# A change to a kernel

A Trainium2 kernel in raw Bass. Each change is traced through the code before it is run; then its result is given, and at the end why.

## The inputs

From the reference program:

~~~python
kernel_name = 'mk_decoder_postln_d2_seqx_r4_93d3ae'
~~~

The reference program's inputs, by name, type and shape:

~~~text
x: float32 [4, 512, 256]
ctx_1024: float32 [4, 512, 256]
mask_BxSxS2_bk1: bool [4, 512, 512]
L0_attn_fwd_in_proj_w: float32 [1024, 256]
L0_attn_fwd_conv_w: float32 [512, 4]
L0_attn_fwd_conv_b: float32 [512]
L0_attn_fwd_x_proj_w: float32 [48, 512]
L0_attn_fwd_dt_proj_w: float32 [512, 16]
L0_attn_fwd_dt_proj_b: float32 [512]
L0_attn_fwd_A_log: float32 [512, 16]
L0_attn_fwd_D: float32 [512]
L0_attn_fwd_out_proj_w: float32 [256, 512]
L0_attn_bwd_in_proj_w: float32 [1024, 256]
L0_attn_bwd_conv_w: float32 [512, 4]
L0_attn_bwd_conv_b: float32 [512]
L0_attn_bwd_x_proj_w: float32 [48, 512]
L0_attn_bwd_dt_proj_w: float32 [512, 16]
L0_attn_bwd_dt_proj_b: float32 [512]
L0_attn_bwd_A_log: float32 [512, 16]
L0_attn_bwd_D: float32 [512]
L0_attn_bwd_out_proj_w: float32 [256, 512]
L0_attn_ln_gamma: float32 [256]
L0_attn_ln_beta: float32 [256]
L0_xattn_w_q: float32 [16, 256, 64]
L0_xattn_w_k: float32 [16, 256, 64]
L0_xattn_w_v: float32 [16, 256, 64]
L0_xattn_w_o: float32 [1024, 256]
L0_xattn_b_o: float32 [256]
L0_xattn_gamma: float32 [256]
L0_xattn_beta: float32 [256]
L0_ffn_shared_up: float32 [1, 256, 1024]
L0_ffn_shared_down: float32 [1, 1024, 256]
L0_ffn_routed_up: float32 [8, 256, 1024]
L0_ffn_routed_down: float32 [8, 1024, 256]
L0_ffn_router_w: float32 [256, 8]
L1_attn_Wq: float32 [256, 256]
L1_attn_bq: float32 [256]
L1_attn_Wk: float32 [256, 256]
L1_attn_bk: float32 [256]
L1_attn_Wv: float32 [256, 256]
L1_attn_bv: float32 [256]
L1_attn_Wo: float32 [256, 256]
L1_attn_bo: float32 [256]
L1_attn_Wq_lsr: float32 [16, 16, 32]
L1_attn_Wk_lsr: float32 [16, 16, 32]
L1_xattn_W_Q: float32 [16, 256, 16]
L1_xattn_W_K: float32 [16, 256, 16]
L1_xattn_W_V: float32 [16, 256, 16]
L1_xattn_g_w: float32 [256, 256]
L1_xattn_g_b: float32 [256]
L1_xattn_out_w: float32 [256, 256]
L1_xattn_out_b: float32 [256]
L1_ffn_t_emb: float32 [4, 256]
L1_ffn_sw1: float32 [256, 512]
L1_ffn_sb1: float32 [512]
L1_ffn_sw3: float32 [256, 512]
L1_ffn_sb3: float32 [512]
L1_ffn_sw2: float32 [512, 256]
L1_ffn_sb2: float32 [256]
L1_ffn_w1: float32 [8, 256, 256]
L1_ffn_b1: float32 [8, 256]
L1_ffn_w2: float32 [8, 256, 256]
L1_ffn_b2: float32 [8, 256]
~~~

## The kernel

This version passes the check below. Parts that the changes do not touch are left out, as marked.

~~~python
from contextlib import ExitStack
import concourse.bass as bass
import numpy as np
from concourse import mybir
F32 = mybir.dt.float32
U8 = mybir.dt.uint8
ALU = mybir.AluOpType
ACT = mybir.ActivationFunctionType
AX_X = mybir.AxisListType.X
P = 128
NB, L, D = 4, 512, 256
TOK = NB * L
NT = TOK // P
LT = L // P
# ... lines 15 to 18 left out
TILES = 39
def mamba_stage(nc, d, yo_dram, bc_dram):
    with ExitStack() as ctx:
        sb = lambda name, shape, dt=F32: ctx.enter_context(nc.sbuf_tensor("m_" + name, shape, dt))
        ps = lambda name, shape: ctx.enter_context(nc.psum_tensor("m_" + name, shape, F32))
        sem = lambda name: nc.alloc_semaphore("m_" + name)
        NU = 2 * NB
        NP = 2
        NG = NS // NP
# ... lines 28 to 31 left out
        xT = sb("xT", [P, KD, L])
# ... lines 33 to 36 left out
        ident = sb("ident", [P, P])
# ... lines 38 to 82 left out
        numbers = {}
# ... lines 84 to 447 left out
def norm_stage(nc, name, x, xT, ident_dram, first=None, out=None):
    with ExitStack() as ctx:
        sb = lambda n, shape, dt=F32: ctx.enter_context(nc.sbuf_tensor(name + n, shape, dt))
        used = []
        def sem(n):
            used.append(nc.alloc_semaphore(name + n))
            return used[-1]
        ident = sb("ident", [P, P])
        eps = sb("eps", [P, 1])
        stat = sb("stat", [P, LT, 6])
# ... lines 458 to 460 left out
            yo = sb("yo", [P, NT, D])
            gb = sb("gb", [P, 2, D])
        psT = ctx.enter_context(nc.psum_tensor(name + "psT", [P, 2, KD, L], F32))
        loaded = sem("loaded")
        step = sem("step")
        var_ready = sem("var_ready")
        std_ready = sem("std_ready")
        normed = sem("normed")
        turned = sem("turned")
# ... lines 470 to 474 left out
        with nc.Block() as block:
# ... lines 476 to 492 left out
            def _(dve):
                dve.wait_ge(loaded, 16 * LOADS)
                steps = [0]
                def link(ins):
                    steps[0] += 1
                    ins.then_inc(step, 1)
                    dve.wait_ge(step, steps[0])
                def norm(rows, n, last):
# ... lines 501 to 506 left out
                    for t in range(LT):
                        ins = dve.tensor_scalar(rows[:, t, :], rows[:, t, :], mv[:, n % 2, t, 0:1],
# ... lines 509 to 538 left out
            if out is None:
                @block.tensor
                def _(pe):
                    pe.wait_ge(loaded, 16 * LOADS)
                    for b in range(NB):
# ... lines 544 to 546 left out
                        for k in range(KD):
                            for t in range(LT):
                                mm = pe.transpose(psT[:, b % 2, k, t * P:(t + 1) * P],
                                                  x[:, LT * b + t, k * P:(k + 1) * P], ident[:])
# ... lines 551 to 559 stand in the diff
        sb = lambda name, shape, dt=F32: ctx.enter_context(nc.sbuf_tensor("c_" + name, shape, dt))
        ps = lambda name, shape: ctx.enter_context(nc.psum_tensor("c_" + name, shape, F32))
        used = []
        def sem(name):
            used.append(nc.alloc_semaphore("c_" + name))
            return used[-1]
        ident = sb("ident", [P, P])
        wq = sb("wq", [P, KD, NH * HD])
        wk = sb("wk", [P, KD, NH * HD])
# ... lines 569 to 602 stand in the diff
        v_loaded = sem("v_loaded")
        res_loaded = sem("res_loaded")
        mask_loaded = sem("mask_loaded")
        blank_ready = sem("blank_ready")
        blanked = sem("blanked")
        bias_ready = sem("bias_ready")
        first_full = sem("first_full")
        first_act = sem("first_act")
        first_dve = sem("first_dve")
        s_full = sem("s_full")
        s_read = sem("s_read")
        max_ready = sem("max_ready")
# ... lines 615 to 622 stand in the diff
        x_free = sem("x_free")
        res_ready = sem("res_ready")
        step = sem("step")
        var_ready = sem("var_ready")
        std_ready = sem("std_ready")
        added = sem("added")
        yo_loaded = sem("yo_loaded")
        x_loaded = [sem(f"x_loaded{n}") for n in range(2)]
        gb_loaded = sem("gb_loaded")
        yo_added = sem("yo_added")
        n_var = sem("n_var")
        n_root = sem("n_root")
        before_ready = sem("before_ready")
        behind_ready = sem("behind_ready")
# ... lines 637 to 650 stand in the diff
            b, u = divmod(n, UNITS)
            if 1 <= b < NB and u in BEHIND:
# ... lines 653 to 660 left out
        for use in [("yo", 0), ("x", 0)]:
# ... lines 662 to 671 left out
        def kept_by_act(i):
            return sum(on_act(n) for n in range(i + 1))
        def kept_by_dve(i):
            return i + 1 - kept_by_act(i)
        with nc.Block() as block:
            @block.sync
            def _(sp):
                rows_of = lambda a: a.rearrange("(b t p) c -> b p t c", p=P, t=LT)
                sp.dma_start(yo[:], rows_of(yo_dram)[0]).then_inc(yo_loaded, 16)
                sp.dma_start(ctxT[:, 0], d["ctxT"][:, :, 0:L]).then_inc(ctx_loaded[0], 16)
                sp.dma_start(wk[:], d["wk"]).then_inc(loaded[0], 16)
                sp.dma_start(gb[:], d["gb"].partition_broadcast(P)).then_inc(gb_loaded, 16)
                sp.dma_start(x[:, 0:LT, :], rows_of(d["x"])[0]).then_inc(x_loaded[0], 16)
                sp.dma_start(wv[:], d["wv"]).then_inc(v_loaded, 16)
                sp.dma_start(ident[:], d["ident"]).then_inc(loaded[1], 16)
                sp.dma_start(wq[:], d["wq"]).then_inc(loaded[1], 16)
                sp.dma_start(mask[:], d["mask"].rearrange("b (t p) k -> b p t k", p=P)[0]).then_inc(mask_loaded, 16)
                for b in range(1, NB):
# ... lines 690 to 722 stand in the diff
                        pool.wait_ge(res_loaded, 16 * (n // UNITS) + 16)
                        if n < UNITS:
                            pool.wait_ge(blanked, 16)
# ... lines 726 to 728 left out
            def _(pe):
                def project(out, b, what, m):
                    src = ctxT[:, b % 2]
                    for k in range(KD):
                        if what == "k":
                            w, r = wk[:, k, m * P:(m + 1) * P], src[:, k, :]
                        elif what == "q":
                            w, r = wq[:, k, m * P:(m + 1) * P], xT[:, k, b * L:(b + 1) * L]
                        else:
                            w, r = src[:, k, m % LT * P:(m % LT + 1) * P], wv[:, k, m // LT * L:(m // LT + 1) * L]
                        mm = pe.matmul(out, w, r, start=(k == 0), stop=(k == KD - 1))
                    return mm
                def first(i):
# ... lines 742 to 785 stand in the diff
                        mm = pe.transpose(bank[:, t * P:(t + 1) * P], x[:, b * LT + t, k * P:(k + 1) * P], ident[:])
                    return mm
                def extra(n):
                    b, u = divmod(n, UNITS)
                    r = numbers[n]
                    if r >= 1:
                        pe.wait_ge(x_free, r)
# ... lines 793 to 808 left out
                    else:
                        pe.wait_ge(ctx_loaded[(b + 1) % 2], 16 * ((b + 1) // 2 + 1))
                        mm = project(psX[:], b + 1, *AHEAD[u])
                    mm.then_inc(x_full, 1)
                def needed(n):
                    b, u = divmod(n, UNITS)
                    if b == 0:
                        if n == 0:
                            pe.wait_ge(first_act, kept_by_act(len(FIRST) - 1))
# ... lines 818 to 831 stand in the diff
                    needed(n)
                    scores(n)
                for n in range(TOTAL + 8):
                    b, u = divmod(n, UNITS)
# ... lines 836 to 886 stand in the diff
                def keep_extra(n):
                    b, u = divmod(n, UNITS)
                    if b >= 1 and u in OUT:
                        return
                    if u in BEFORE or u in AFTER:
                        to, k = (b + 1, BEFORE[u]) if u in BEFORE else (b - 1, AFTER[u])
                        act.wait_ge(x_full, numbers[n] + 1)
                        act.copy(xT[:, k, to * L:(to + 1) * L], psX[:]).then_inc(x_free, 1)
# ... lines 895 to 913 stand in the diff
                    keep_first(i)
                norm_root("x", 0)
# ... lines 916 to 921 left out
                scale(0)
# ... lines 923 to 930 stand in the diff
                        softmax(n + 2)
                    if LT <= n < TOTAL + LT and n % LT == LT - 1:
# ... lines 933 to 947 left out
            def _(dve):
                copy = lambda dst, src, scale: dve.tensor_scalar(dst, src, scale, None, ALU.mult)
                def make_bias(b):
                    dve.wait_ge(mask_loaded, 16 * b + 16)
                    if b >= 1:
                        dve.wait_ge(s_read, 2 * UNITS * b)
                    dve.tensor_scalar(bias[:], mask[:], MASKED, None, ALU.mult).then_inc(bias_ready, 1)
                def row_max(n):
                    b, u = divmod(n, UNITS)
                    t = u % LT
# ... lines 958 to 984 stand in the diff
                        t = OUT[u]
                        dve.wait_ge(x_full, numbers[n] + 1)
                        if t == 0:
                            dve.wait_ge(res_ready, b)
# ... lines 989 to 1001 stand in the diff
                    ins.then_inc(step, 1)
                    dve.wait_ge(step, steps[0])
                def statistics(b):
                    for t in range(LT):
                        link(dve.bn_stats(stat[:, t, :], res[:, t, :]))
# ... lines 1007 to 1013 stand in the diff
                    link(dve.reciprocal(std[:], std[:]))
# ... lines 1015 to 1017 left out
                def scale(b):
# ... lines 1019 to 1021 left out
                def add_to_x(b):
                    xs = x[:, LT * b:LT * (b + 1), :]
                    link(dve.tensor_tensor(xs, xs, res[:], ALU.add))
# ... lines 1025 to 1034 stand in the diff
                    for t in range(LT):
                        link(dve.tensor_scalar(rows[:, t, :], rows[:, t, :], n_mv[:, t, 0:1], n_std[:, t:t + 1],
                                               ALU.subtract, ALU.mult))
                    if done:
                        dve.nop().then_inc(done, 1)
                batch = lambda b: x[:, LT * b:LT * (b + 1), :]
                def yo_stats(b):
                    dve.wait_ge(yo_loaded, 16 * (b + 1))
# ... lines 1043 to 1050 left out
                def yo_add(b):
# ... lines 1052 to 1056 left out
                    dve.nop().then_inc(yo_added, 1)
# ... lines 1058 to 1068 left out
                for part in before_parts.values():
                    part(0)
                dve.wait_ge(loaded[2], 32)
# ... lines 1072 to 1078 stand in the diff
                for n in range(TOTAL + 8):
                    b, u = divmod(n, UNITS)
                    if n + 2 < TOTAL:
                        if (n + 2) % UNITS == 0:
                            make_bias((n + 2) // UNITS)
                        row_max(n + 2)
# ... lines 1085 to 1091 stand in the diff
                        before_parts[u](b + 1)
                    if b >= 1 and u in norm_parts and n < TOTAL:
# ... lines 1094 to 1102 left out
def moe_stage(nc, d, x, xT, xs_dram, y_dram):
    NR, F = 8, 1024
    NF = F // P
    NC = 2 * NT
    CH = NT // 2
    EARLY = 5
    with ExitStack() as ctx:
        sb = lambda name, shape, dt=F32: ctx.enter_context(nc.sbuf_tensor("e_" + name, shape, dt))
        ps = lambda name, shape: ctx.enter_context(nc.psum_tensor("e_" + name, shape, F32))
        used = []
        def sem(name):
            used.append(nc.alloc_semaphore("e_" + name))
            return used[-1]
        ident = sb("ident", [P, P])
        before = sb("before", [P, 2, P])
# ... lines 1118 to 1128 left out
        eps = sb("eps", [P, 1])
        stat = sb("stat", [P, LT, 6])
# ... lines 1131 to 1179 left out
        t_full = sem("t_full")
# ... lines 1181 to 1189 left out
        turned = sem("turned")
# ... lines 1191 to 1284 left out
                def turn_x(i):
                    pe.wait_ge(xs_loaded[i % 4], 16 * (i // 4 + 1))
                    if i == 0:
                        pe.wait_ge(added, EARLY)
                    else:
                        pe.wait_ge(xsT_ready, i)
                    for k in range(KD):
                        mm = pe.transpose(psE[:, 3, k * P:(k + 1) * P], xs[:, i % 4, k * P:(k + 1) * P], ident[:])
                    mm.then_inc(xs_full, 1)
# ... lines 1294 to 1397 left out
                def link(ins):
                    count[0] += 1
                    ins.then_inc(step, 1)
                    dve.wait_ge(step, count[0])
# ... lines 1402 to 1507 left out
def causal_attention_stage(nc, d, x, xT, nxt):
    NH, HD, RANK, SLOT = 16, 16, 32, 32
    NG, QH = 4, 4
    NM = NH // QH
    UNITS = NH // 2 * LT
    TOTAL = NB * UNITS
    with ExitStack() as ctx:
        sb = lambda name, shape, dt=F32: ctx.enter_context(nc.sbuf_tensor("a_" + name, shape, dt))
        ps = lambda name, shape: ctx.enter_context(nc.psum_tensor("a_" + name, shape, F32))
        sem = lambda name: nc.alloc_semaphore("a_" + name)
        ident = sb("ident", [P, P])
# ... lines 1519 to 1522 left out
        rows = sb("rows", [P, 2, D])
# ... lines 1524 to 1528 left out
        pr = sb("pr", [P, 3, 2, L])
        nmx = sb("nmx", [P, 4, 2])
        pT = sb("pT", [P, 2, QH, 13, P])
        oE = sb("oE", [P, 2, L])
        share = sb("share", [P, LT * QH])
        shareB = sb("shareB", [P, LT, P])
        oT = sb("oT", [P, NG, L])
        eps = sb("eps", [P, 1])
        stat = sb("stat", [P, LT, 6])
        mv = sb("mv", [P, LT, 2])
        rstd = sb("rstd", [P, LT])
        psS = ps("psS", [P, 4, L])
        psT = ps("psT", [P, 2, L])
        psO = ps("psO", [P, L])
        psX = ps("psX", [P, L])
# ... lines 1544 to 1549 left out
        t_full = sem("t_full")
        t_act = sem("t_act")
        t_dve = sem("t_dve")
        attended = sem("attended")
        o_copied = sem("o_copied")
        x_full = sem("x_full")
        x_free = sem("x_free")
        share_ready = sem("share_ready")
# ... lines 1558 to 1569 left out
        PROJ = [("qk", 0), ("qk", 2), ("qkl", 0), ("qkl", NM), ("v", 0), ("v", 1), ("qkl", 1), ("qkl", NM + 1),
                ("qk", 1), ("qk", 3), ("qkl", 2), ("qkl", NM + 2), ("qkl", 3), ("qkl", NM + 3)]
        NPROJ = len(PROJ)
# ... lines 1573 to 1576 left out
        numbers = {}
        at = NPROJ
# ... lines 1579 to 1649 left out
                def turn(n):
                    pe.wait_ge(p_ready, 2 * (n + 1))
                    first, last = item(n)
                    for m in range(first, last):
                        if m >= 2:
                            pe.wait_ge((t_dve, t_act)[m % 2], m // 2)
                        for at, (i, k) in enumerate(blocks(n % LT, m % PER_PAIR)):
                            mm = pe.transpose(psT[:, m % 2, at * P:(at + 1) * P], pr[:, n % 3, i, k * P:(k + 1) * P], ident[:])
                        mm.then_inc(t_full, 1)
                def attend(q, k):
                    if k == 0:
                        pe.wait_ge(t_dve, 6 * (q + 1))
                        pe.wait_ge(t_act, 6 * (q + 1))
                        if q >= 1:
                            pe.wait_ge(o_copied, q)
                    b, g = divmod(q, NG)
                    for i in range(QH):
                        mm = pe.matmul(psO[SLOT * i:SLOT * (i + 1), k * P:L], v[:, b % 2, k, QH * g + i, :],
                                       pT[:, q % 2, i, 4 * k:3 * k + LT, :].rearrange("p t c -> p (t c)"), start=(k == 0), stop=(k == LT - 1),
                                       skip_group_check=True)
                    if k == LT - 1:
                        mm.then_inc(attended, 1)
# ... lines 1672 to 1691 left out
                def turn_x(b, k, bank):
                    if k == 0:
                        pe.wait_ge(normed, LT * (b + 1))
                    for t in range(LT):
                        mm = pe.transpose(bank[:, t * P:(t + 1) * P], x[:, LT * b + t, k * P:(k + 1) * P], ident[:])
                    return mm
# ... lines 1698 to 1739 left out
                def keep_proj(b, i, number):
                    what, m = PROJ[i]
                    if what == "v":
                        return
                    act.wait_ge(x_full, number + 1)
                    if what == "qk":
                        a, t = divmod(m, KD)
                        act.activation(qk[:, a, t, :], psX[:], ACT.Identity, bias=cols[:, a, t:t + 1]).then_inc(x_free, 1)
                    else:
                        a, t = divmod(m, NM)
                        act.activation(qkl[:, b % 2, a, t, :], psX[:], ACT.Identity,
                                       scale=RANK ** -0.5 if a == 0 else 1.0).then_inc(x_free, 1)
# ... lines 1752 to 1814 left out
                def keep_proj(b, i, number):
                    what, m = PROJ[i]
                    if what != "v":
                        return
                    dve.wait_ge(x_full, number + 1)
                    if b >= 2 and m == 0:
                        dve.wait_ge(attended, NG * (b - 1))
                    dve.tensor_tensor(v[:, b % 2, 2 * m:2 * m + 2, :, 0:HD],
                                      psX[:].rearrange("p (t h e) -> p t h e", t=2, e=HD),
                                      rows[:, 0, :].rearrange("p (h e) -> p h e", e=HD).unsqueeze(1).broadcast_to([P, 2, NH, HD]),
                                      ALU.add).then_inc(x_free, 1)
# ... lines 1826 to 1872 left out
                def link(ins):
                    steps[0] += 1
                    ins.then_inc(step, 1)
                    dve.wait_ge(step, steps[0])
# ... lines 1877 to 1918 left out
        sb = lambda name, shape: ctx.enter_context(nc.sbuf_tensor("r_" + name, shape, F32))
        self.ident = sb("ident", [P, P])
        self.w = {n: sb(n, [P, KD, D]) for n in ("rv", "rk", "rq", "rg", "ro")}
        self.rows = sb("rows", [P, 2, D])
# ... lines 1923 to 1936 left out
def retention_stage(nc, d, x, xT, mine, nxt):
    NH, HD, PAD = 16, 16, 32
    HM = P // PAD
    NM = NH // HM
    with ExitStack() as ctx:
        sb = lambda name, shape, dt=F32: ctx.enter_context(nc.sbuf_tensor("r_" + name, shape, dt))
        ps = lambda name, shape: ctx.enter_context(nc.psum_tensor("r_" + name, shape, F32))
        used = []
        def sem(name):
            used.append(nc.alloc_semaphore("r_" + name))
            return used[-1]
        ident, w, rows = mine.ident, mine.w, mine.rows
# ... lines 1949 to 1951 left out
        eps = sb("eps", [P, 1])
        v = sb("v", [P, 2, LT, NH, PAD])
        part = sb("part", [P, 2, 2, 2, D])
# ... lines 1955 to 1965 left out
        stat = sb("stat", [P, LT, 6])
# ... lines 1967 to 1969 left out
        psS = ps("psS", [P, 4, L])
        psO = ps("psO", [P, L])
        psC = ps("psC", [P, L])
        table_loaded = [sem(f"table_loaded{a}") for a in range(2)]
        blank = sem("blank")
# ... lines 1975 to 1989 left out
        attended = sem("attended")
        o_kept = sem("o_kept")
# ... lines 1992 to 1995 left out
        var_ready = sem("var_ready")
# ... lines 1997 to 2065 left out
                def project(b, n):
                    what, g = divmod(n, 2)
                    if n == 0:
                        pe.wait_ge(cb_loaded[b % 2], 16 * (b // 2 + 1))
                        pe.wait_ge(loaded[0], 64)
                    use = 4 * b + n // 2
                    if use >= 1:
                        pe.wait_ge(a_free[n % 2], use)
                    src = cb[:, b % 2] if what < 2 else xT[:, :, b * L:(b + 1) * L]
                    for t in range(2):
                        for k in range(KD):
                            mm = pe.matmul(psA[:, n % 2, t * D:(t + 1) * D], src[:, k, (2 * g + t) * P:(2 * g + t + 1) * P],
                                           w[("rv", "rk", "rq", "rg")[what]][:, k, :], start=(k == 0), stop=(k == KD - 1))
                    mm.then_inc(a_full, 1)
# ... lines 2080 to 2089 left out
                def turn(b, n):
                    a, m = divmod(n, NM)
                    bank, full = s_bank("turn", b, n)
                    if m == 0:
                        pe.wait_ge(rot_ready, 4 * b + 2 * a + 2)
                    for t in range(LT):
                        mm = pe.transpose(bank[:, t * P:(t + 1) * P], pad[:, a, t, HM * m:HM * (m + 1), :].rearrange("p h e -> p (h e)"),
                                          ident[:])
                    mm.then_inc(full, 1)
# ... lines 2099 to 2166 left out
                def turn_x(b):
                    pe.wait_ge(normed, b + 1)
                    for k in range(KD):
                        bank, full = s_bank("x", b, k)
                        for t in range(LT):
                            mm = pe.transpose(bank[:, t * P:(t + 1) * P], x[:, b * LT + t, k * P:(k + 1) * P], ident[:])
                        mm.then_inc(full, 1)
# ... lines 2174 to 2200 left out
                def keep_turned(b, n):
                    src, free = from_s("turn", b, n)
                    act.copy(padT[:, n // NM, n % NM, :], src).then_inc(padT_ready, 1)
                    act.wait_ge(padT_ready, 8 * b + n + 1)
                    act.nop().then_inc(free, 1)
# ... lines 2206 to 2280 left out
                def link(ins):
                    steps[0] += 1
                    ins.then_inc(step, 1)
                    dve.wait_ge(step, steps[0])
# ... lines 2285 to 2399 left out
        sb = lambda name, shape: ctx.enter_context(nc.sbuf_tensor("h_" + name, shape, F32))
# ... lines 2401 to 2411 left out
def hashed_moe_stage(nc, d, x, xT, x_dram, out, mine):
    NC, HS, HR = 8, 512, 256
    NI = TOK // NC
    MS, MR = HS // P, HR // P
    EXPERTS = [((11 * r) % NC, (11 * r + 7919) % NC) for r in range(NC)]
    with ExitStack() as ctx:
        sb = lambda name, shape, dt=F32: ctx.enter_context(nc.sbuf_tensor("h_" + name, shape, dt))
        ps = lambda name, shape: ctx.enter_context(nc.psum_tensor("h_" + name, shape, F32))
        sem = lambda name: nc.alloc_semaphore("h_" + name)
        s1, s3, s2, w1, cols, w_loaded = mine.s1, mine.s3, mine.s2, mine.w1, mine.cols, mine.loaded
        w2 = sb("w2", [P, NC, MR, D])
        rows = sb("rows", [P, 1 + NC, D])
        shift = sb("shift", [P, NC, D])
        eps = sb("eps", [P, 1])
# ... lines 2426 to 2429 left out
        stat = sb("stat", [P, 2 * NC, 6])
# ... lines 2431 to 2448 left out
        var_ready = sem("var_ready")
# ... lines 2450 to 2456 left out
        with nc.Block() as block:
# ... lines 2458 to 2534 left out
            def _(act):
                act.wait_ge(w_loaded[0], 48)
                for r in range(NC):
# ... lines 2538 to 2545 left out
                    for e in range(2):
                        act.wait_ge(up_full, r * UPS + MS + e + 1)
                        for m in range(MR):
                            at = 2 * MS + EXPERTS[r][e] * MR + m
                            act.activation(hr[:, r % 2, e, m, :], up_bank(r, MS + e)[:, m, :], ACT.Gelu,
                                           bias=cols[:, at:at + 1]).then_inc(hr_ready, 1)
# ... lines 2552 to 2555 left out
            def _(dve):
# ... lines 2557 to 2564 left out
                def add(r):
# ... lines 2566 to 2577 left out
                    for g in range(2):
                        dve.wait_ge(stats, 2 * r + g + 1)
                        dve.bn_aggr(mv[:, 2 * r + g, :], stat[:, 2 * r + g, :]).then_inc(var_ready, 1)
# ... lines 2581 to 2586 left out
                dve.reciprocal(rstd[:], rstd[:]).then_inc(inverted, 1)
# ... lines 2588 to 2590 left out
                                      ALU.subtract, ALU.mult).then_inc(normed, 1)
def decoder_kernel(nc, d, out):
# ... lines 2593 to 2604 stand in the diff
            causal_attention_stage(nc, d, x, xT, ahead)
            last = HashedLoads(nc, ctx)
# ... lines 2607 to 2632 left out
def retention_tables():
# ... lines 2634 to 2637 left out
    scale = base[None] ** ((pos - L // 2) / 512.0)
# ... lines 2639 to 2655 left out
    rows = lambda *names: np.stack([i[n] for n in names])
# ... lines 2657 to 2701 left out
~~~

## The check

Each version is built for the chip and then run in the instruction-level simulator with its race detector on. The run must end, and the outputs must be finite and agree with the reference within bounds. A version can fail by a data race, a semaphore race, a deadlock, NaN or inf, wrong values, a read of memory that it has not written, or a refusal by the build. The simulator fills memory that was never written with NaN and refuses most reads of bytes that still belong to an earlier tile.

## Change 1, to the kernel above

~~~diff
--- before.py
+++ after.py
@@ -551,9 +551,12 @@
                             mm.then_inc(turned, 1)
         nc.clear_and_free_semaphores(used)
         nc.all_engine_barrier()
-def cross_attention_stage(nc, d, x, xT, xs_dram, yo_dram):
+def cross_attention_stage(nc, d, x, xT, xs_dram, yo_dram, v_dram):
     NH, HD = 16, 64
     NM = NH * HD // P
+    SQ = 32
+    NQ = P // SQ
+    NK = L // SQ
     UNITS = NM * LT
     TOTAL = NB * UNITS
     with ExitStack() as ctx:
@@ -569,34 +572,32 @@
         wv = sb("wv", [P, KD, NH * HD])
         wo = sb("wo", [P, NM, D])
         rows = sb("rows", [P, 3, D])
-        blank = sb("blank", [P, 1, D])
         ctxT = sb("ctxT", [P, 2, KD, L])
         res = sb("res", [P, LT, D])
         mask = sb("mask", [P, LT, L], U8)
         bias = sb("bias", [P, LT, L])
         kT = sb("kT", [P, NM, L])
         qT = sb("qT", [P, NM, L])
-        v = sb("v", [P, LT, NH * HD])
+        stage = sb("stage", [P, 2, L])
+        vr = sb("vr", [P, 2, NK, P])
         pr = sb("pr", [P, 3, 2, L])
         pT = sb("pT", [P, 2, 2, LT, L])
         oT = sb("oT", [P, NM, L])
         mx = sb("mx", [P, 2, 2])
         nmx = sb("nmx", [P, 3, 2])
-        spare = sb("spare", [P, 4])
-        total = sb("total", [P, 4, 2])
-        share = sb("share", [P, 4, 2])
+        spare = sb("spare", [P, 16])
+        total = sb("total", [P, 2, 2])
+        share = sb("share", [P, 3, 2])
         stat = sb("stat", [P, LT, 6])
         mv = sb("mv", [P, LT, 2])
-        std = sb("std", [P, LT])
+        std = spare[:, 4:8]
         yo = sb("yo", [P, LT, D])
         gb = sb("gb", [P, 2, D])
-        eps = sb("eps", [P, 1])
-        n_stat = sb("n_stat", [P, LT, 6])
+        eps = spare[:, 12:13]
         n_mv = sb("n_mv", [P, LT, 2])
-        n_std = sb("n_std", [P, LT])
-        psS = ps("psS", [P, 4, L])
-        psT = ps("psT", [P, 2, L])
-        psO = ps("psO", [P, L])
+        n_std = spare[:, 8:12]
+        psS = ps("psS", [P, 3, L])
+        psO = ps("psO", [P, NQ, L])
         psX = ps("psX", [P, L])
         loaded = [sem(f"loaded{n}") for n in range(3)]
         ctx_loaded = [sem(f"ctx_loaded{s}") for s in range(2)]
@@ -615,8 +616,10 @@
         p_ready = sem("p_ready")
         share_ready = sem("share_ready")
         p_scaled = [sem(f"p_scaled{i}") for i in range(2)]
-        t_full = [sem(f"t_full{i}") for i in range(2)]
-        t_kept = [sem(f"t_kept{i}") for i in range(2)]
+        turned = sem("turned")
+        staged = sem("staged")
+        v_stored = [sem(f"v_stored{i}") for i in range(2)]
+        vr_loaded = [sem(f"vr_loaded{i}") for i in range(2)]
         attended = sem("attended")
         o_kept = sem("o_kept")
         x_full = sem("x_full")
@@ -637,14 +640,14 @@
         edge_full = sem("edge_full")
         edge_kept = sem("edge_kept")
         MASKED = -1e30
-        FIRST = [("k", m) for m in range(NM)] + [("v", m) for m in range(NM)] + [("q", m) for m in range(NM)]
+        FIRST = [(what, m) for m in range(NM) for what in "kv"] + [("q", m) for m in range(NM)]
         NKV = 2 * NM
-        AHEAD = {8: ("k", 0), 9: ("k", 1), 12: ("q", 0), 13: ("q", 1)}
+        AHEAD = {14: ("k", 0), 15: ("k", 1), 18: ("q", 0), 19: ("q", 1)}
         AHEAD.update({4 * m + 8 + s: (what, m) for m in range(2, 6) for s, what in enumerate("kq")})
         AHEAD.update({22: ("v", 0), 23: ("v", 1), 26: ("v", 2), 27: ("v", 3)})
         BEFORE = {10: 0, 11: 1}
         AFTER = {30: 0, 31: 1}
-        BEHIND = {0: ("k", 6), 1: ("q", 6), 2: ("k", 7), 3: ("q", 7), 14: ("v", 4), 15: ("v", 5), 18: ("v", 6), 19: ("v", 7)}
+        BEHIND = {0: ("k", 6), 1: ("q", 6), 2: ("k", 7), 3: ("q", 7), 8: ("v", 4), 9: ("v", 5), 12: ("v", 6), 13: ("v", 7)}
         OUT = {4: 0, 5: 1, 6: 2, 7: 3}
         numbers = {}
         for n in range(TOTAL + 8):
@@ -690,33 +693,74 @@
                     sp.dma_start(x[:, b * LT:(b + 1) * LT, :], rows_of(d["x"])[b]).then_inc(x_loaded[1], 16)
                 sp.dma_start(rows[:], d["rows"].partition_broadcast(P)).then_inc(loaded[2], 16)
                 sp.dma_start(wo[:], d["wo"]).then_inc(loaded[2], 16)
-                for b in range(NB):
-                    if b + 1 < NB:
-                        sp.wait_ge(yo_added, b + 1)
-                        sp.dma_start(yo[:], rows_of(yo_dram)[b + 1]).then_inc(yo_loaded, 16)
-                        if b == 1:
-                            sp.wait_ge(first_full, NKV)
-                        elif b >= 2:
-                            sp.wait_ge(x_full, numbers[UNITS * (b - 1) + 19] + 1)
-                        sp.dma_start(ctxT[:, (b + 1) % 2], d["ctxT"][:, :, (b + 1) * L:(b + 2) * L])\
-                            .then_inc(ctx_loaded[(b + 1) % 2], 16)
-                        sp.wait_ge(bias_ready, b + 1)
-                        sp.dma_start(mask[:], d["mask"].rearrange("b (t p) k -> b p t k", p=P)[b + 1]).then_inc(mask_loaded, 16)
+                def store_v(b, m):
+                    sp.wait_ge(staged, NM * b + m + 1)
+                    sp.dma_start(v_dram[b, m % LT * P:(m % LT + 1) * P, m // LT * L:(m // LT + 1) * L], stage[:, m % 2, :])\
+                        .then_inc(v_stored[m % 2], 16)
+                def load_vr(p):
+                    b, m = divmod(p, NM)
+                    for s in range(2):
+                        sp.wait_ge(v_stored[s], 16 * (NM * b + LT * (m // LT) + LT) // 2)
+                    if p >= 2:
+                        sp.wait_ge(attended, p - 1)
+                    for a in range(NQ):
+                        sp.dma_start(vr[SQ * a:SQ * (a + 1), p % 2],
+                                     v_dram[b].rearrange("(k j) c -> j k c", j=SQ)[:, :, m * P:(m + 1) * P])\
+                            .then_inc(vr_loaded[p % 2], 16)
+                def load_yo(b):
+                    sp.wait_ge(yo_added, b)
+                    sp.dma_start(yo[:], rows_of(yo_dram)[b]).then_inc(yo_loaded, 16)
+                def load_ctx(b):
+                    if b == 2:
+                        sp.wait_ge(first_full, NKV)
+                    elif b >= 3:
+                        sp.wait_ge(x_full, numbers[UNITS * (b - 2) + 13] + 1)
+                    sp.dma_start(ctxT[:, b % 2], d["ctxT"][:, :, b * L:(b + 1) * L]).then_inc(ctx_loaded[b % 2], 16)
+                def load_mask(b):
+                    sp.wait_ge(bias_ready, b)
+                    sp.dma_start(mask[:], d["mask"].rearrange("b (t p) k -> b p t k", p=P)[b]).then_inc(mask_loaded, 16)
+                def load_res(b):
                     if b >= 1:
                         sp.wait_ge(added, b)
-                    sp.dma_start(res[:], d["ctx"].rearrange("(b t p) c -> b p t c", p=P, t=LT)[b]).then_inc(res_loaded, 16)
+                    sp.dma_start(res[:], rows_of(d["ctx"])[b]).then_inc(res_loaded, 16)
+                load_ctx(1)
+                load_res(0)
+                for m in range(LT):
+                    store_v(0, m)
+                load_vr(0)
+                load_yo(1)
+                for m in range(LT, NM):
+                    store_v(0, m)
+                load_vr(1)
+                load_ctx(2)
+                for n in range(TOTAL):
+                    b, u = divmod(n, UNITS)
+                    if u == 0 and b + 1 < NB:
+                        load_mask(b + 1)
+                    if n % LT == LT - 1 and n // LT + 1 in range(2, NB * NM):
+                        load_vr(n // LT + 1)
+                    if u == 6 and b + 2 < NB:
+                        load_yo(b + 2)
+                    if u == 18 and b >= 1:
+                        load_res(b)
+                    if b >= 1 and u in BEHIND and BEHIND[u][0] == "v":
+                        store_v(b, BEHIND[u][1])
+                    if u == 20 and b >= 1 and b + 2 < NB:
+                        load_ctx(b + 2)
+                    if b + 1 < NB and u in AHEAD and AHEAD[u][0] == "v":
+                        store_v(b + 1, AHEAD[u][1])
             @block.gpsimd
             def _(pool):
                 pool.memset(eps[:], 1e-5).then_inc(blank_ready, 1)
-                pool.memset(blank[:], 0.0).then_inc(blank_ready, 1)
+                pool.memset(oT[:, 0, 0:D], 0.0).then_inc(blank_ready, 1)
                 pool.wait_ge(blank_ready, 2)
-                pool.dma_start(xs_dram.rearrange("(i p) c -> p i c", p=P), blank[:].broadcast_to([P, TILES, D]))\
+                pool.dma_start(xs_dram.rearrange("(i p) c -> p i c", p=P), oT[:, 0:1, 0:D].broadcast_to([P, TILES, D]))\
                     .then_inc(blanked, 16)
                 pool.wait_ge(loaded[2], 32)
                 def scale(n):
                     pool.wait_ge(share_ready, n + 1)
                     s = pr[:, n % 3, 0, :]
-                    pool.tensor_scalar(s, s, share[:, n % 4, 0:1], None, ALU.mult).then_inc(p_scaled[0], 1)
+                    pool.tensor_scalar(s, s, share[:, n % 3, 0:1], None, ALU.mult).then_inc(p_scaled[0], 1)
                 for n in range(TOTAL):
                     scale(n)
                     if n % UNITS == 24:
@@ -742,44 +786,39 @@
                     if i == 0:
                         pe.wait_ge(ctx_loaded[0], 16)
                         pe.wait_ge(loaded[0], 16)
-                    if i == NM:
+                    if i == 1:
                         pe.wait_ge(v_loaded, 16)
                     if i == NKV:
                         pe.wait_ge(edge_kept, KD)
-                    if i >= 4:
-                        pe.wait_ge(first_act, kept_by_act(i - 4))
-                    if i >= 4 and kept_by_dve(i - 4):
-                        pe.wait_ge(first_dve, kept_by_dve(i - 4))
-                    project(psS[:, i % 4, :], 0, *FIRST[i]).then_inc(first_full, 1)
+                    if i >= 3:
+                        pe.wait_ge(first_act, kept_by_act(i - 3))
+                    if i >= 3 and kept_by_dve(i - 3):
+                        pe.wait_ge(first_dve, kept_by_dve(i - 3))
+                    project(psS[:, i % 3, :], 0, *FIRST[i]).then_inc(first_full, 1)
                 def scores(n):
                     b, u = divmod(n, UNITS)
                     m, t = divmod(u, LT)
-                    if n >= 2:
-                        pe.wait_ge(s_read, 2 * (n - 1))
+                    if n >= 1:
+                        pe.wait_ge(s_read, 2 * n - 1)
                     for i in range(2):
                         at = HD * i
-                        mm = pe.matmul(psS[:, 2 * (n % 2) + i, :], qT[at:at + HD, m, t * P:(t + 1) * P], kT[at:at + HD, m, :],
+                        mm = pe.matmul(psS[:, (2 * n + i) % 3, :], qT[at:at + HD, m, t * P:(t + 1) * P], kT[at:at + HD, m, :],
                                        start=True, stop=True)
                     mm.then_inc(s_full, 1)
-                def turn(n):
-                    for i in range(2):
-                        pe.wait_ge(p_scaled[i], n + 1)
-                        if n >= 1:
-                            pe.wait_ge(t_kept[i], n)
-                        for k in range(LT):
-                            mm = pe.transpose(psT[:, i, k * P:(k + 1) * P], pr[:, n % 3, i, k * P:(k + 1) * P], ident[:])
-                        mm.then_inc(t_full[i], 1)
-                def attend(p, k):
-                    if k == 0:
-                        pe.wait_ge(t_kept[0], LT * (p + 1))
-                        pe.wait_ge(t_kept[1], LT * (p + 1))
+                def attend(p, part):
+                    if part == 0:
+                        pe.wait_ge(turned, 2 * LT * (p + 1))
+                        pe.wait_ge(vr_loaded[p % 2], 64 * (p // 2 + 1))
                         if p >= 1:
                             pe.wait_ge(o_kept, p)
-                    m = p % NM
-                    for i in range(2):
-                        mm = pe.matmul(psO[HD * i:HD * (i + 1), :], v[:, k, (2 * m + i) * HD:(2 * m + i + 1) * HD],
-                                       pT[:, p % 2, i, k, :], start=(k == 0), stop=(k == LT - 1), skip_group_check=True)
-                    if k == LT - 1:
+                    for k in range(NK // LT * part, NK // LT * (part + 1)):
+                        for a in range(NQ):
+                            rows32 = slice(SQ * a, SQ * (a + 1))
+                            for i in range(2):
+                                mm = pe.matmul(psO[HD * i:HD * (i + 1), a, 0:P], vr[rows32, p % 2, k, HD * i:HD * (i + 1)],
+                                               pT[rows32, p % 2, i, :, SQ * k:SQ * (k + 1)],
+                                               start=(k == 0), stop=(k == NK - 1), skip_group_check=True)
+                    if part == LT - 1:
                         mm.then_inc(attended, 1)
                 def turn_x(bank, b, k):
                     for t in range(LT):
@@ -818,14 +857,14 @@
                             pe.wait_ge(first_dve, kept_by_dve(len(FIRST) - 1))
                     elif u % LT == 0:
                         m = u // LT
-                        made = UNITS * (b - 1) + (12 + m if m < 2 else 4 * m + 9) if m < 6 else UNITS * b + 2 * (m - 6) + 1
+                        made = UNITS * (b - 1) + (18 + m if m < 2 else 4 * m + 9) if m < 6 else UNITS * b + 2 * (m - 6) + 1
                         pe.wait_ge(x_free, numbers[made] + 1)
                 for i in range(NKV):
                     first(i)
                 pe.wait_ge(loaded[1], 32)
                 pe.wait_ge(before_ready, 1)
                 for k in range(KD):
-                    turn_x(psT[:, k, :], 0, k).then_inc(edge_full, 1)
+                    turn_x(psO[:, k, :], 0, k).then_inc(edge_full, 1)
                 for i in range(NKV, len(FIRST)):
                     first(i)
                 for n in range(2):
@@ -836,51 +875,47 @@
                     if n + 2 < TOTAL:
                         needed(n + 2)
                         scores(n + 2)
-                    if n < TOTAL:
-                        turn(n)
                     if LT <= n < TOTAL + LT:
-                        p = n // LT - 1
-                        if p >= NM and p % NM in (0, 4) and n % LT == 0:
-                            pe.wait_ge(x_free, numbers[p // NM * UNITS + (19 if p % NM else -5)] + 1)
-                        attend(p, n % LT)
+                        attend(n // LT - 1, n % LT)
                     if n in numbers:
                         extra(n)
                 pe.wait_ge(behind_ready, NB)
                 for k in range(KD):
-                    turn_x(psT[:, k, :], NB - 1, k).then_inc(edge_full, 1)
+                    turn_x(psO[:, k, :], NB - 1, k).then_inc(edge_full, 1)
             def keep_proj(eng, copy, out, b, what, m):
                 if what == "k":
                     return copy(kT[:, m, :], out, 1.0)
                 if what == "q":
                     return copy(qT[:, m, :], out, HD ** -0.5)
-                return copy(v[:, m % LT, m // LT * L:(m // LT + 1) * L], out, 1.0)
+                return copy(stage[:, m % 2, :], out, 1.0)
             @block.scalar
             def _(act):
                 copy = lambda dst, src, scale: act.activation(dst, src, ACT.Copy, scale=scale)
+                def slot_free(b, m):
+                    if NM * b + m >= 2:
+                        act.wait_ge(v_stored[m % 2], 16 * ((NM * b + m) // 2))
                 def softmax(n):
                     act.wait_ge(max_ready, n + 1)
-                    if n >= 4:
-                        act.wait_ge(p_scaled[0], n - 3)
+                    if n >= 2:
+                        act.wait_ge(share_ready, n - 1)
+                    if n >= 3:
+                        act.wait_ge(p_scaled[0], n - 2)
                     for i in range(2):
                         s = pr[:, n % 3, i, :]
-                        act.activation(s, s, ACT.Exp, bias=nmx[:, n % 3, i:i + 1], accum_out=total[:, n % 4, i:i + 1])\
+                        act.activation(s, s, ACT.Exp, bias=nmx[:, n % 3, i:i + 1], accum_out=total[:, n % 2, i:i + 1])\
                             .then_inc(p_ready, 1)
                 def scale(n):
                     act.wait_ge(share_ready, n + 1)
                     s = pr[:, n % 3, 1, :]
-                    act.activation(s, s, ACT.Copy, scale=share[:, n % 4, 1:2]).then_inc(p_scaled[1], 1)
-                def keep_turned(n):
-                    p, t = divmod(n, LT)
-                    act.wait_ge(t_full[1], n + 1)
-                    if p >= 2:
-                        act.wait_ge(attended, p - 1)
-                    act.copy(pT[:, p % 2, 1, :, t * P:(t + 1) * P], psT[:, 1, :].rearrange("p (k q) -> p k q", q=P))\
-                        .then_inc(t_kept[1], 1)
+                    act.activation(s, s, ACT.Copy, scale=share[:, n % 3, 1:2]).then_inc(p_scaled[1], 1)
                 def keep_out(p):
+                    if p == 0:
+                        act.wait_ge(blanked, 16)
                     act.wait_ge(attended, p + 1)
                     if p >= NM and p % NM == 0:
                         act.wait_ge(x_full, numbers[p // NM * UNITS + 7] + 1)
-                    act.copy(oT[:, p % NM, :], psO[:]).then_inc(o_kept, 1)
+                    act.copy(oT[:, p % NM, :].rearrange("p (t a q) -> p a t q", a=NQ, q=SQ),
+                             psO[:, :, 0:P].rearrange("p a (t q) -> p a t q", q=SQ)).then_inc(o_kept, 1)
                 def root(b):
                     act.wait_ge(var_ready, b + 1)
                     act.activation(std[:], mv[:, :, 1], ACT.Sqrt, scale=D / (D - 1)).then_inc(std_ready, 1)
@@ -895,19 +930,28 @@
                         return
                     use = BEHIND[u] if b >= 1 and u in BEHIND else AHEAD[u]
                     to = b if b >= 1 and u in BEHIND else b + 1
-                    if use[0] == "k" or use[0] == "v" and use[1] % 2 == 0:
-                        act.wait_ge(x_full, numbers[n] + 1)
-                        keep_proj(act, copy, psX[:], to, *use).then_inc(x_free, 1)
+                    act.wait_ge(x_full, numbers[n] + 1)
+                    if use[0] == "v":
+                        slot_free(to, use[1])
+                    ins = keep_proj(act, copy, psX[:], to, *use).then_inc(x_free, 1)
+                    if use[0] == "v":
+                        act.wait_ge(x_free, numbers[n] + 1)
+                        act.nop().then_inc(staged, 1)
                 def norm_root(*use):
                     act.wait_ge(n_var, norm_no[use] + 1)
                     act.activation(n_std[:], n_mv[:, :, 1], ACT.Sqrt, bias=eps[:]).then_inc(n_root, 1)
                 def keep_edge(b, n):
                     for k in range(KD):
                         act.wait_ge(edge_full, KD * n + k + 1)
-                        act.copy(xT[:, k, b * L:(b + 1) * L], psT[:, k, :]).then_inc(edge_kept, 1)
+                        act.copy(xT[:, k, b * L:(b + 1) * L], psO[:, k, :]).then_inc(edge_kept, 1)
                 def keep_first(i):
                     act.wait_ge(first_full, i + 1)
-                    keep_proj(act, copy, psS[:, i % 4, :], 0, *FIRST[i]).then_inc(first_act, 1)
+                    if FIRST[i][0] == "v":
+                        slot_free(0, FIRST[i][1])
+                    keep_proj(act, copy, psS[:, i % 3, :], 0, *FIRST[i]).then_inc(first_act, 1)
+                    if FIRST[i][0] == "v":
+                        act.wait_ge(first_act, kept_by_act(i))
+                        act.nop().then_inc(staged, 1)
                 act.wait_ge(blank_ready, 2)
                 norm_root("yo", 0)
                 for i in range(4):
@@ -923,8 +967,6 @@
                 softmax(1)
                 for n in range(TOTAL + 8):
                     b, u = divmod(n, UNITS)
-                    if n < TOTAL:
-                        keep_turned(n)
                     if n + 1 < TOTAL:
                         scale(n + 1)
                     if n + 2 < TOTAL:
@@ -958,27 +1000,27 @@
                     if u == 0:
                         dve.wait_ge(bias_ready, b + 1)
                     if n >= 3:
-                        dve.wait_ge(t_full[1], n - 2)
+                        dve.wait_ge(turned, 2 * (n - 2))
                     dve.wait_ge(s_full, n + 1)
                     for i in range(2):
                         dve.memset(spare[:, i:i + 1], 0.0)
-                        dve.tensor_tensor_reduce(pr[:, n % 3, i, :], psS[:, 2 * (n % 2) + i, :], bias[:, t, :], 1.0, -3e38,
+                        dve.tensor_tensor_reduce(pr[:, n % 3, i, :], psS[:, (2 * n + i) % 3, :], bias[:, t, :], 1.0, -3e38,
                                                  ALU.add, ALU.max, mx[:, n % 2, i:i + 1]).then_inc(s_read, 1)
                     dve.wait_ge(s_read, 2 * n + 2)
                     dve.tensor_scalar(nmx[:, n % 3, :], mx[:, n % 2, :], -1.0, None, ALU.mult).then_inc(max_ready, 1)
                 def invert(n):
                     dve.wait_ge(p_ready, 2 * n + 2)
-                    if n >= 4:
-                        dve.wait_ge(p_scaled[0], n - 3)
-                        dve.wait_ge(p_scaled[1], n - 3)
-                    dve.reciprocal(share[:, n % 4, :], total[:, n % 4, :]).then_inc(share_ready, 1)
-                def keep_turned(n):
+                    if n >= 3:
+                        dve.wait_ge(p_scaled[0], n - 2)
+                        dve.wait_ge(p_scaled[1], n - 2)
+                    dve.reciprocal(share[:, n % 3, :], total[:, n % 2, :]).then_inc(share_ready, 1)
+                def turn(n):
                     p, t = divmod(n, LT)
-                    dve.wait_ge(t_full[0], n + 1)
                     if p >= 2:
                         dve.wait_ge(attended, p - 1)
-                    dve.tensor_copy(pT[:, p % 2, 0, :, t * P:(t + 1) * P], psT[:, 0, :].rearrange("p (k q) -> p k q", q=P))\
-                        .then_inc(t_kept[0], 1)
+                    for i in range(2):
+                        dve.wait_ge(p_scaled[i], n + 1)
+                        dve.transpose(pT[:, p % 2, i, t, :], pr[:, n % 3, i, :]).then_inc(turned, 1)
                 def keep_extra(n):
                     b, u = divmod(n, UNITS)
                     if b >= 1 and u in OUT:
@@ -989,13 +1031,6 @@
                         link(dve.tensor_tensor(res[:, t, :], res[:, t, :], psX[:, 0:D], ALU.add))
                         dve.nop().then_inc(x_free, 1)
                         return
-                    if u in BEFORE or u in AFTER:
-                        return
-                    use = BEHIND[u] if b >= 1 and u in BEHIND else AHEAD[u]
-                    to = b if b >= 1 and u in BEHIND else b + 1
-                    if use[0] == "q" or use[0] == "v" and use[1] % 2 == 1:
-                        dve.wait_ge(x_full, numbers[n] + 1)
-                        keep_proj(dve, copy, psX[:], to, *use).then_inc(x_free, 1)
                 steps = [0]
                 def link(ins):
                     steps[0] += 1
@@ -1007,7 +1042,8 @@
                     dve.memset(spare[:, 2:3], 0.0)
                     for t in range(LT):
                         ins = dve.bn_aggr(mv[:, t, :], stat[:, t, :])
-                    ins.then_inc(var_ready, 1)
+                    link(ins)
+                    dve.nop().then_inc(var_ready, 1)
                 def normalise(b):
                     dve.wait_ge(std_ready, b + 1)
                     link(dve.tensor_scalar(std[:], std[:], 1e-3, None, ALU.add))
@@ -1025,10 +1061,11 @@
                     dve.nop().then_inc(added, 1)
                 def norm_stats(rows, *use):
                     for t in range(LT):
-                        link(dve.bn_stats(n_stat[:, t, :], rows[:, t, :]))
+                        link(dve.bn_stats(stat[:, t, :], rows[:, t, :]))
                     for t in range(LT):
-                        ins = dve.bn_aggr(n_mv[:, t, :], n_stat[:, t, :])
-                    ins.then_inc(n_var, 1)
+                        ins = dve.bn_aggr(n_mv[:, t, :], stat[:, t, :])
+                    link(ins)
+                    dve.nop().then_inc(n_var, 1)
                 def norm_apply(rows, done, *use):
                     dve.wait_ge(n_root, norm_no[use] + 1)
                     link(dve.reciprocal(n_std[:], n_std[:]))
@@ -1072,7 +1109,7 @@
                 make_bias(0)
                 for i in range(NKV + 1, len(FIRST), 2):
                     dve.wait_ge(first_full, i + 1)
-                    keep_proj(dve, copy, psS[:, i % 4, :], 0, *FIRST[i]).then_inc(first_dve, 1)
+                    keep_proj(dve, copy, psS[:, i % 3, :], 0, *FIRST[i]).then_inc(first_dve, 1)
                 row_max(0)
                 row_max(1)
                 invert(0)
@@ -1085,7 +1122,7 @@
                     if n + 1 < TOTAL:
                         invert(n + 1)
                     if n < TOTAL:
-                        keep_turned(n)
+                        turn(n)
                     if n in numbers:
                         keep_extra(n)
                     if b + 1 < NB and u in before_parts:
@@ -2593,12 +2630,13 @@
     dram = lambda name, shape: nc.dram_tensor(name, shape, F32, kind="Internal").ap()
     yo_dram = dram("yo_dram", [TOK, D])
     bc_dram = dram("bc_dram", [NB, 2, 2 * NS, L])
+    v_dram = dram("v_dram", [NB, L, 1024])
     x_dram = dram("x_dram", [TOK, D])
     xs_dram = dram("xs_dram", [TILES * P, D])
     y_dram = dram("y_dram", [TILES * P, D])
     mamba_stage(nc, d, yo_dram, bc_dram)
     with nc.sbuf_tensor("x_rows", [P, NT, D], F32) as x, nc.sbuf_tensor("x_cols", [P, KD, TOK], F32) as xT:
-        cross_attention_stage(nc, d, x, xT, xs_dram, yo_dram)
+        cross_attention_stage(nc, d, x, xT, xs_dram, yo_dram, v_dram)
         moe_stage(nc, d, x, xT, xs_dram, y_dram)
         with ExitStack() as ctx:
             ahead = RetentionLoads(nc, ctx)
~~~

### Trace

1. Hunks in order. The signature gains `v_dram`, with SQ=32, NQ=4, NK=16. In SBUF, `blank`, `v`, `n_stat` go; `stage` and `vr` arrive; `spare` widens to hold `std`, `n_std`, `eps`; `total` has 2 slots and `share` 3. PSUM becomes psS 3 banks, psO 4, psX 1. Semaphores `t_full`/`t_kept` give way to `turned`, `staged`, `v_stored`, `vr_loaded`. FIRST, AHEAD and BEHIND are reordered. The sync queue is rewritten. Pool blanks from `oT`. PE uses three score banks, drops `turn`, and tiles `attend`. ACT takes every k/q/v copy. DVE gains `turn`. The statistics share `stat`. A DRAM tensor is added.

2. Space. PSUM is 3+4+1 = 8 banks, exactly full. SBUF per partition: x and xT 32768, ident 512, four weights 32768, rows 3072, ctxT 8192, res 4096, mask 2048, bias 8192, kT and qT 32768, stage 4096, vr 16384, pr 12288, pT 32768, oT 16384, yo 4096, gb 2048. That is 212480. The small ones (16+24+64+16+24+96+32+32) add 304, giving 212784 against about 208 KiB. With 32-byte rounding it is 212832. It fits with almost nothing to spare; a coarser rounding would not. The folding of `std`, `n_std` and `eps` into `spare` matches that limit.

3. Is the arithmetic of the new attention right? `dve.transpose(pT[:, p % 2, i, t, :], pr[:, n % 3, i, :])` transposes 32×32 blocks independently, as the Trainium skill states for the VectorE transpose. So pT[32a+j, t, 32k+q] holds P(query 128t+32a+q, key 32k+j). `"(k j) c -> j k c"` puts V(key 32k+j) at vr[32a+j, k]. The matmul contracts j over rows 32a..32a+31 and sums k=0..15 into psO[64i+d, a, 32t+q]. `keep_out` maps (a, t, q) to column 128t+32a+q. Values agree.

4. Does the row tiling collide in PSUM? The Trainium skill's PSUM page warns that different row tiles must not write one bank concurrently. Row tile a writes only bank a of psO. i=0 and i=1 share a row tile and hit quadrants 0–1 and 2–3, so `start=(k == 0)` clears only its own group's bits. Operand starts 0/32/64/96 and output starts 0/64 are legal. The rhs is [32,4,32] against a [64,128] output; the element counts agree at 128.

5. Score banks (2n+i)%3: n=0 uses 0,1; n=1 uses 2,0; n=2 uses 1,2; n=3 uses 0,1. Wait 2n-1: n=1 needs 1 read (bank 0 free); n=2 needs 3 (bank 1 from read 2, bank 2 from read 3); n=3 needs 5 (bank 0 read 4, bank 1 read 5). The period is three and every case closes. For FIRST, `i - 3` covers the reuse, and `needed(0)` waits for all copies.

6. Softmax rings. softmax(n) rewrites total[n%2] after `share_ready, n - 1`, which is invert(n-2), the reader. invert(n) rewrites share[n%3] after both p_scaled reach n-2, i.e. scale(n-3) done. row_max(n) rewrites pr[n%3] after `turned, 2 * (n - 2)`, i.e. turn(n-3). turn(n) waits both scales, and from p=2 waits `attended, p - 1` for the pT half. attend(p) waits turned 8(p+1), which is turn(4p+3). Closed.

7. Staging. v block index i=8b+m uses slot i%2. `slot_free` waits 16*(i//2): i=2 needs store 0; i=8 needs four stores of that parity. At most one store per semaphore is therefore in flight. ACT signals `staged` by a nop only after waiting on its own copy's x_free or first_act count, so the nop is no early signal. load_vr waits 8*(8b+4(m//4)+4): p=0 gives 32 (two per parity), p=4 gives 64, p=12 gives 128. All match the half of V read. Four loads raise vr_loaded by 64; the next use of that half waits attended p-1, after attend(p-2) consumed its own 64. No mixed meeting of a wait is possible.

8. Can the sync queue deadlock? At the start store_v(0,0..3) needs four v copies; v2 waits for v0's store, already ahead in the queue. load_yo(1) needs yo_add(0), which rests on loads issued earlier and on ACT's `norm_root("yo", 0)`, before `keep_first`. v6 then waits on store 4, behind load_yo(1); nothing yo_add needs appears behind it. In the loop n=7 asks load_vr(2), needing attended 1, raised at PE n=7; attend(2) starts at n=12. n=31 asks load_vr(8), whose V blocks were stored at u=22,23,26,27. n=47 asks load_vr(12), with stores at u=8,9,12,13. n=127 is excluded, since 32 is outside the range.

9. load_yo(b+2) at u=6 waits yo_add(b+1). The part table is left out; the turn of x for b+1 at u=10 follows `before_ready`, so the add precedes it, and attend at u=12 still gets its load. load_res at u=18 waits `added, b`; that table is also left out. Pool already holds at u=24 for res_loaded, so the add must come about there or sooner; a late position would matter, but no printed line shows one.

10. Projection schedule. AHEAD, BEHIND, OUT, BEFORE, AFTER occupy 0..31 without overlap. k0 at u=14 overwrites kT after scores m=0 (u 0–3). `made` = 18+m names q0 and q1, after k at 14 and 15. q0 at 18 follows xT turns at 10 and 11. ctx(3) waits numbers[45], the last reader (v7 at u=13 of batch 1); ctx(2) waits NKV, after every k/v of batch 0. Closed.

11. Edges and small buffers. The first turn_x into psO is emptied before `edge_kept, KD` lets q projections start. The final one follows `behind_ready, NB`, whose chain runs through the OUT projections of oT, hence after the last keep_out. `stat` is reused only after `link(ins)` on the last aggregate, and the added nop signals after that wait. `spare` users touch columns 0–2, 4–7, 8–11, 12, which are disjoint. oT's zeros are read by the blanking DMA; `act.wait_ge(blanked, 16)` precedes the first keep_out. Pool writes oT, `blank_ready` 2, then the DMA reads.

12. Weighing. No certain fault appears. Remaining risks are the SBUF margin, the hidden part tables behind the sync waits, and the builder's shape checks on the three-dimensional rhs. The riskiest new access is the load of `vr` from `v_dram`; `sp.wait_ge(v_stored[s], ...)` closes its read and `sp.wait_ge(attended, p - 1)` its overwrite. The forecast is a pass.

Verdict before the run: it passes the check (chance of passing: 77 in 100).

### Result

The version passed the check. It also gave the right result on a Trainium2 chip.

## Why change 1 passed

A near version deadlocked:

~~~text
DeadlockException: Deadlock detected!
simulate(): machine quiescent with 25 timeline(s) still parked — deadlock:
  core 0 I-11903: parked on SemWait { wait: SyncWait { sync_type: semaphore, id: 157, ant_name: Some("c_v_stored1"), wait_mode: sem_ge_imm, wait_value: Some(112), wait_reg: None }, receive_overhead_ns: 8 }
  core 0 I-13811: parked on SemWait { wait: SyncWait { sync_type: semaphore, id: 147, ant_name: Some("c_s_full"), wait_mode: sem_ge_imm, wait_value: Some(56), wait_reg: None }, receive_overhead_ns: 7 }
[cut]
~~~

From that version to this one:

~~~diff
--- before.py
+++ after.py
@@ -643,10 +643,10 @@
         FIRST = [(what, m) for m in range(NM) for what in "kv"] + [("q", m) for m in range(NM)]
         NKV = 2 * NM
-        AHEAD = {8: ("k", 0), 9: ("k", 1), 12: ("q", 0), 13: ("q", 1)}
+        AHEAD = {14: ("k", 0), 15: ("k", 1), 18: ("q", 0), 19: ("q", 1)}
         AHEAD.update({4 * m + 8 + s: (what, m) for m in range(2, 6) for s, what in enumerate("kq")})
         AHEAD.update({22: ("v", 0), 23: ("v", 1), 26: ("v", 2), 27: ("v", 3)})
         BEFORE = {10: 0, 11: 1}
         AFTER = {30: 0, 31: 1}
-        BEHIND = {0: ("k", 6), 1: ("q", 6), 2: ("k", 7), 3: ("q", 7), 14: ("v", 4), 15: ("v", 5), 18: ("v", 6), 19: ("v", 7)}
+        BEHIND = {0: ("k", 6), 1: ("q", 6), 2: ("k", 7), 3: ("q", 7), 8: ("v", 4), 9: ("v", 5), 12: ("v", 6), 13: ("v", 7)}
         OUT = {4: 0, 5: 1, 6: 2, 7: 3}
         numbers = {}
@@ -715,5 +715,5 @@
                         sp.wait_ge(first_full, NKV)
                     elif b >= 3:
-                        sp.wait_ge(x_full, numbers[UNITS * (b - 2) + 19] + 1)
+                        sp.wait_ge(x_full, numbers[UNITS * (b - 2) + 13] + 1)
                     sp.dma_start(ctxT[:, b % 2], d["ctxT"][:, :, b * L:(b + 1) * L]).then_inc(ctx_loaded[b % 2], 16)
                 def load_mask(b):
@@ -858,5 +858,5 @@
                     elif u % LT == 0:
                         m = u // LT
-                        made = UNITS * (b - 1) + (12 + m if m < 2 else 4 * m + 9) if m < 6 else UNITS * b + 2 * (m - 6) + 1
+                        made = UNITS * (b - 1) + (18 + m if m < 2 else 4 * m + 9) if m < 6 else UNITS * b + 2 * (m - 6) + 1
                         pe.wait_ge(x_free, numbers[made] + 1)
                 for i in range(NKV):
~~~

The likeliest place to break is the sync queue, which runs stores of V and reloads of it in one fixed order. At n=47 (batch 1, u=15) it meets `load_vr(12)`, whose `v_stored` wait is 16*(8+4+4)//2 = 128 on each semaphore: all eight V blocks of batch 1 must be stored. Within one n, `load_vr` stands before the `store_v` calls.

The new `BEHIND` makes v4 to v7 at u=8, 9, 12, 13, so their four stores are already queued.

The near version made them at u=14, 15, 18, 19. There only v4's store preceded `load_vr(12)`; those of v5, v6 and v7 stood behind it. ACT copies v7 at u=19 after `slot_free(1, 7)`, which waits for 16*(15//2) = 112 on `c_v_stored1`. That needs v5's store, stuck behind `load_vr(12)`. The printed wait I-11903 carries exactly this value and name.

I-13811, waiting for 56 on `c_s_full`, fits `row_max(55)`; by the code, PE stops at n=52 in `attend(12, 0)`, whose wait for 64*7 = 448 on `vr_loaded[0]` needs `load_vr(12)`, so `scores(55)` of n=53 never ran.

The rule comes from the code: one queue, in order, must not wait for work issued behind it. The other two hunks adjust waits to the new places.

The trace in hindsight. Step 8 decided it: it places the stores for `load_vr(12)` at u=8, 9, 12, 13, ahead of n=47, the point where the near version stuck. Step 7's 128 recounts as 16*16//2.

Step 1 is false in one clause: ACT does not take every k/q/v copy, since the DVE loop with `first_dve` still copies every second q block of batch 0. 

Step 9 rested on left-out part tables, and step 11's chain through `behind_ready` did as well. The pass settles that those orders end in the simulator, and by the build that the SBUF total of step 2 fits. The stated chip run gave the right result too.

To carry over. When stores and the reloads that depend on them share one in-order queue, check for each reload that every store it counts is issued earlier, and that the producers of those stores, reusing a staging slot, do not wait on a store behind it.
